# A change to a kernel

A Trainium2 kernel in raw Bass for eight cores. Each change is traced through the code before it is run; then its result is given, and at the end why.

## The inputs

From the reference program:

~~~python
kernel_name = 'mk_seq_postln_d1_jaxref_1024_f1c22a'
~~~

The reference program's inputs, by name, type and shape, before any split over the cores:

~~~text
L0_attn_src: float32 [2, 8192, 1024]
L0_attn_ln1_g: float32 [1024]
L0_attn_ln1_b: float32 [1024]
L0_attn_ln2_g: float32 [1024]
L0_attn_ln2_b: float32 [1024]
L0_attn_W1: float32 [1024, 4096]
L0_attn_b1: float32 [4096]
L0_attn_W2: float32 [4096, 1024]
L0_attn_b2: float32 [1024]
L0_ffn_Wg: float32 [8, 1024]
L0_ffn_bg: float32 [8]
L0_ffn_w1: float32 [8, 2048, 1024]
L0_ffn_w2: float32 [8, 1024, 1024]
~~~

## The kernel

This version passes the check below. Parts that the changes do not touch are left out, as marked.

~~~python
import numpy as np
import ml_dtypes
import concourse.bass as bass
import concourse.mybir as mybir
from concourse.bass_utils import run_bass_kernel_spmd
F32 = mybir.dt.float32
BF16 = mybir.dt.bfloat16
I32 = mybir.dt.int32
U32 = mybir.dt.uint32
AF = mybir.ActivationFunctionType
ALU = mybir.AluOpType
AX = mybir.AxisListType
NCORES = 8
T = 2048
HALO = 256
TH = T + 2 * HALO
D = 1024
DC = 8
H = 16
S = 8192
DFF = 4096
NHC = DFF // 128
NT = T // 128
NKT = TH // 128
NB = NT // 2
E = 8
MDFF = 2048
LN_EPS = 1e-5
CAP = 640
CT = CAP // 128
CH = CAP // 2
NSLOT = E * CAP
ROW = 1088
BIG = 4096.0
W_CT = 512
W_F = 520
W_S = 528
W_T = 536
PRE = (1, 4)
NOS = 5
SBUF_BASE = 16512
SBUF_END = 229376 - 64
class Ctr:
    def __init__(self, nc, name):
        self.h = nc.alloc_semaphore(name)
        self.n = 0
    def inc(self, instr, k=1):
        instr.then_inc(self.h, k)
        self.n += k
        return (self.h, self.n)
    def now(self):
        return (self.h, self.n)
class Bump:
    def __init__(self, lo, hi):
        self.at, self.hi = lo, hi
    def take(self, nbytes):
        o = (self.at + 31) // 32 * 32
        self.at = o + nbytes
        assert self.at <= self.hi, (self.at, self.hi)
        return o
class Builder:
# ... lines 62 to 64 left out
        self.te, self.ve, self.se, self.sy, self.ge = nc.tensor, nc.vector, nc.scalar, nc.sync, nc.gpsimd
# ... lines 66 to 75 left out
    def wait(self, eng, *toks):
        for tok in toks:
            if tok is None:
                continue
            h, n = tok
            key = (eng.engine, id(h))
            if self.seen.get(key, 0) >= n:
                continue
            self.seen[key] = n
            eng.wait_ge(h, n)
    def dram(self):
        nc = self.nc
        def ext(name, shape, dt=F32):
            return nc.dram_tensor(name, shape, dt, kind="ExternalInput").ap()
# ... lines 90 to 100 left out
        self.d_sut = ext("sut", [128, 128], BF16)
        self.d_vones = ext("vones", [128, NKT], BF16)
        self.d_misc = ext("misc", [128, 48])
        self.d_out = nc.dram_tensor("out", [T, D], F32, kind="ExternalOutput").ap()
        self.d_y = nc.dram_tensor("y_d", [T, D], F32, kind="Internal").ap()
        self.d_acc = nc.dram_tensor("acc_d", [T, D], F32, kind="Internal").ap()
        self.d_pw1 = nc.dram_tensor("pw1_d", [len(PRE), 128, DC, MDFF], BF16, kind="Internal").ap()
        self.d_pw2 = nc.dram_tensor("pw2_d", [len(PRE), 128, DC, D], BF16, kind="Internal").ap()
        self.d_xg = nc.dram_tensor("xg_d", [NSLOT, ROW // 2], I32, kind="Internal").ap()
    def sbuf(self):
        nc = self.nc
        def at(name, shape, dt, off):
            return nc.alloc_sbuf_tensor_at(name, shape, dt, offset=off).ap()
        cb = Bump(SBUF_BASE, SBUF_BASE + 4352)
        def con(name, shape, dt):
            n = int(np.prod(shape[1:])) * (2 if dt == BF16 else 4)
            return at(name, shape, dt, cb.take(n))
# ... lines 118 to 125 left out
        self.MISC = con("misc_s", [128, 48], F32)
        self.VONES = con("vones_s", [128, NKT], BF16)
        self.CTALL = con("ctall_s", [128, NT, E], F32)
        self.NEGM = con("negm_s", [128, 1], F32)
        self.MROW = con("mrow_s", [128, 1], F32)
# ... lines 131 to 162 left out
        RO = W2O + 65536
# ... lines 164 to 172 left out
        RA = nb.at
# ... lines 174 to 179 left out
        self.ES = at("es", [128, 4, 1280], BF16, x.take(4 * 2560))
        self.TMP = at("tmpa", [128, 2, 256], F32, x.take(2 * 1024))
        self.ONESF = at("onesf_s", [1, 128], F32, x.take(512))
        self.IDENTF = at("identf_s", [128, 128], F32, x.take(512))
# ... lines 184 to 192 left out
        self.SB = [at(f"sb{k}", [128, D], F32, b.take(4096)) for k in range(2)]
        assert u3 + 4096 + 2 * 2176 + 2048 <= sfo and b.at <= sfo + 4 * 4096
        b.at = sfo + 4 * 4096
        self.UT = at("ut", [128, DC, 256], BF16, b.take(4096))
# ... lines 197 to 223 left out
        self.PS = nc.alloc_psum_tensor("ps", [128, 8, 512], F32).ap()
        self.PSB = self.PS.bitcast(BF16)
    def sems(self):
        nc = self.nc
        self.sT, self.sV, self.sS, self.sP = (Ctr(nc, "s_" + x) for x in "tvsp")
        self.cC = Ctr(nc, "c_const")
        self.cI = Ctr(nc, "c_ident")
# ... lines 231 to 252 left out
    def preload_set(self, name):
        from concourse.hw_specs import get_activation_tables
        names = list(get_activation_tables(self.nc.m.arch).keys())
        self.se.add_instruction(mybir.InstLoadActFuncSet(
            name=self.nc.get_next_instruction_name(), act_func_set_id=names.index(name),
            ins=[], outs=[]))
    def stats(self, k, src):
        ve, sV = self.ve, self.sV
        ve.bn_stats(self.ST[k][:, 0:6], src[:, 0:512])
        self.wait(ve, sV.inc(ve.bn_stats(self.ST[k][:, 6:12], src[:, 512:1024])))
        self.wait(ve, sV.inc(ve.bn_aggr(self.MV[k], self.ST[k])))
        return sV.inc(ve.tensor_scalar_add(self.VE[k], self.MV[k][:, 1:2], LN_EPS))
    def rstd(self, k, v_ve):
        self.wait(self.ge, v_ve)
        return self.sP.inc(self.ge.tensor_tensor(self.RS[k], self.VE[k], self.MH, ALU.pow))
    def key_blocks(self, kts, hp, n, bank, col):
        mm = None
        for x, kt in enumerate(kts):
            for j in range(n):
                c = col + 128 * (n * x + j)
                mm = self.te.matmul(self.PSB[:, bank, c:c + 128], self.VTOK[:, kt % 7, hp + j, 1:129], self.IDENT,
                                    is_transpose=True, start=True, stop=True)
        return self.sT.inc(mm)
    def key_copy(self, eng, ctr, kts, hp, n, bank, col, *toks):
        self.wait(eng, *toks)
        k = len(kts)
        dst = self.SRCB[:, kts[0] % 7:kts[0] % 7 + k, hp:hp + n, :]
        src = self.PSB[:, bank, col:col + 128 * n * k].rearrange("p (k c n) -> p k c n", k=k, c=n)
        return ctr.inc(eng.tensor_copy(dst, src) if eng is self.ve else eng.copy(dst, src))
    def load_sf(self, kt, *free):
        sy = self.sy
        self.wait(sy, *free)
        self.sf_tok[kt] = self.cSF[kt % 7].inc(
            sy.dma_start(out=self.SF[:, kt % 7], in_=self.d_srcP[128 * kt:128 * kt + 128, :]), 16)
    def build_v(self, kt, *free):
        ge, sl = self.ge, kt % 7
        self.wait(ge, *free)
        self.wait(ge, self.sf_tok[kt], self.v_const)
        ge.tensor_copy(self.VTOK[:, sl, :, 0:130:129], self.VONES[:, kt:kt + 1].unsqueeze(1).broadcast_to([128, 8, 2]))
        self.vt_tok[kt] = self.sP.inc(ge.tensor_copy(
            self.VTOK[:, sl, :, 1:129], self.SF[:, kt % 7].rearrange("p (c n) -> p c n", c=8)))
    def load_w(self, i):
        if i < 8:
            r = self.d_w1.rearrange("(c p) n -> p c n", p=128)
            self.w1_tok = self.cW1.inc(self.ge.dma_start(out=self.W1[:, i, :], in_=r[:, i, :]), 16)
        else:
            j = 4 * (i - 8)
            r = self.d_w2.rearrange("(c p) n -> p c n", p=128)
            g = max(0, i - 13)
            self.w2_tok[g] = self.cW2[g].inc(self.ge.dma_start(out=self.W2[:, j:j + 4, :], in_=r[:, j:j + 4, :]), 16)
    def prologue(self):
        te, ve, se, sy, ge = self.te, self.ve, self.se, self.sy, self.ge
        self.k_tok, self.sf_tok, self.vt_tok, self.w2_tok = {}, {}, {}, {}
        rows = self.d_srcP[0:640, :].rearrange("(k p) n -> p k n", p=128)
        PARTS = ((0, 2), (2, 4), (4, 8))
        def load_part(x):
            lo, hi = (128 * h for h in PARTS[x])
            return self.cF[x].inc(sy.dma_start(out=self.SF[:, 0:5, lo:hi], in_=rows[:, :, lo:hi]), 16)
        d_f = [load_part(0)]
        v_ident = self.cI.inc(sy.dma_start(out=self.IDENT, in_=self.d_ident), 16)
        d_f.append(load_part(1))
        self.cC.inc(sy.dma_start(out=self.VONES, in_=self.d_vones), 16)
        self.v_const = self.cC.inc(sy.dma_start(out=self.TRI, in_=self.d_tri), 16)
        d_f.append(load_part(2))
        for kt in range(5):
            self.sf_tok[kt] = d_f[2]
        for kt in (5, 6):
            self.load_sf(kt)
        def cast(eng, ctr, x, k0, k1):
            h0, h1 = PARTS[x]
            self.wait(eng, d_f[x])
            return ctr.inc(eng.tensor_copy(
                self.VTOK[:, k0:k1, h0:h1, 1:129],
                self.SF[:, k0:k1, 128 * h0:128 * h1].rearrange("p k (c n) -> p k c n", n=128)))
        ve.memset(self.ONESF, 1.0)
        ve.memset(self.ONESB, 1.0)
        ve.memset(self.MH, -0.5)
        ve.memzero(self.CZ)
        ve.memset(self.CO, 1.0)
        v_a = cast(ve, self.sV, 0, 0, 3)
        p_a = cast(ge, self.sP, 0, 3, 5)
        self.wait(ve, v_ident)
        v_id = self.sV.inc(ve.tensor_copy(self.IDENTF, self.IDENT))
        self.preload_set("exp_and_others")
        p_b = cast(ge, self.sP, 1, 0, 5)
        self.wait(ge, self.v_const)
        p_one = self.sP.inc(ge.tensor_copy(self.VTOK[:, 0:5, :, 0:130:129],
                                           self.VONES[:, 0:5].unsqueeze(2).unsqueeze(3).broadcast_to([128, 5, 8, 2])))
        self.va_tok = (v_a, p_one)
        for kt in range(5):
            self.vt_tok[kt] = cast(ge, self.sP, 2, kt, kt + 1)
        for kt in (7, 8):
            self.load_sf(kt, v_a, self.vt_tok[kt - 7])
        self.build_v(5)
        self.wait(te, v_a, v_ident)
        t0 = self.key_blocks((0, 1, 2), 0, 2, 0, 0)
        self.wait(te, p_a)
        t1 = self.key_blocks((3, 4), 0, 2, 1, 0)
        k_a = (self.key_copy(se, self.sS, (0, 1, 2), 0, 2, 0, 0, t0), self.key_copy(ve, self.sV, (3, 4), 0, 2, 1, 0, t1))
        self.wait(te, *k_a)
        t = self.sT.inc(te.matmul(self.PS[:, 5, :], self.SRCB[0:64, 2, 0, :], self.SRCB[0:64, 0:4, 0, :],
                                  start=True, stop=True))
        self.wait(te, p_b)
        t0 = self.key_blocks((0, 1, 2), 2, 2, 6, 0)
        t1 = self.key_blocks((3, 4), 2, 2, 7, 0)
        self.wait(ve, t)
        v_m = self.sV.inc(ve.tensor_reduce(self.MROW, self.PS[:, 5, :], AX.X, ALU.max))
        self.k_b = (self.key_copy(se, self.sS, (0, 1, 2), 2, 2, 6, 0, t0),
                    self.key_copy(ve, self.sV, (3, 4), 2, 2, 7, 0, t1))
        def offset():
            self.wait(te, v_m, v_id)
            t = self.sT.inc(te.matmul(self.PS[0:1, 5, 0:128], self.MROW, self.IDENTF, is_transpose=True,
                                      start=True, stop=True))
            self.wait(ve, t)
            v = self.sV.inc(ve.tensor_reduce(self.MROW[0:1, :], self.PS[0:1, 5, 0:128], AX.X, ALU.max))
            self.wait(te, v)
            t = self.sT.inc(te.matmul(self.PS[:, 5, 0:1], self.ONESF, self.MROW[0:1, :], start=True, stop=True))
            self.wait(ve, t)
            return self.sV.inc(ve.tensor_scalar(self.NEGM, self.PS[:, 5, 0:1], -1.0, 24.0, ALU.mult, ALU.add))
        self.offset = offset
    def attention(self):
        te, ve, se, sy, ge = self.te, self.ve, self.se, self.sy, self.ge
        sT, sV, sS, sP = self.sT, self.sV, self.sS, self.sP
        PS, ES = self.PS, self.ES
        NU = NT * 8
        t_qk, t_pv, s_ex, v_mk, v_ev, t_kb = {}, {}, {}, {}, {}, {}
        self.wait(ve, self.v_const)
        tri = self.TRI.unsqueeze(1).broadcast_to([128, 2, 2, 128])
        def qk(n):
            i, hp = divmod(n, 8)
            b0 = 3 * (n % 2)
            if i == 0 and hp in (2, 4):
                self.wait(te, *(self.k_b if hp == 2 else self.k_c))
            if i > 0:
                self.wait(te, self.k_tok[i + 4, hp])
            if n >= 2:
                self.wait(te, s_ex[n - 2])
            mm = t_e4 = None
            for j, hf in ((4, 0), (1, 1), (0, 0), (2, 1), (1, 0), (3, 1), (2, 0), (4, 1), (3, 0), (0, 1)):
                col = 896 * hf + 128 * j
                if (j, hf) == (0, 1):
                    self.wait(te, t_e4)
                mm = te.matmul(PS[:, b0 + col // 512, col % 512:col % 512 + 128],
                               self.SRCB[64 * hf:64 * hf + 64, (i + j) % 7, hp, :],
                               self.SRCB[64 * hf:64 * hf + 64, (i + 2) % 7, hp, :],
                               start=True, stop=True)
                if t_e4 is None:
                    t_e4 = sT.inc(mm)
            t_qk[n] = sT.inc(mm)
        def ex(n):
            b0 = 3 * (n % 2)
            self.wait(se, t_qk[n])
            if n >= 4:
                self.wait(se, t_pv[n - 4])
            src = bass.AP(PS.tensor, PS.offset + 512 * b0, [[4096, 128], [896, 2], [1, 640]])
            s_ex[n] = sS.inc(se.activation(ES[:, n % 4, :].rearrange("p (h k) -> p h k", h=2), src, AF.Exp,
                                           bias=self.NEGM))
        def second_half(x):
            kts = ((0, 1), (2, 3), (4,))[x]
            self.wait(te, self.vt_tok[4], *(self.k_b if x == 0 else self.k_c))
            t = self.key_blocks(kts, 4, 4, 7, 0)
            self.k_c = (self.key_copy(ve, sV, kts, 4, 4, 7, 0, t),)
        def key_part(n):
            i, hp = divmod(n, 8)
            kt = i + 5
            if hp % 2 or kt >= NKT:
                return
            h0, nk = ((0, 0), (0, 3), (3, 3), (6, 2))[hp // 2] if i == 0 else (hp, 2)
            if nk:
                self.wait(te, self.vt_tok[kt])
                t_kb[group(n)] = h0, nk, self.key_blocks((kt,), h0, nk, 6 + group(n) % 2, 520)
        def mask(n):
            self.wait(ve, s_ex[n])
            e = bass.AP(ES.tensor, ES.offset + (n % 4) * 1280, [[5120, 128], [640, 2], [512, 2], [1, 128]])
            v_mk[n] = sV.inc(ve.tensor_mul(e, e, tri))
        def group(n):
            i, hp = divmod(n, 8)
            return 4 * i + hp // 2
        def pv(n):
            i, hp = divmod(n, 8)
            g = group(n)
            bank = 6 + g % 2
            if i == 0 and hp == 0:
                self.wait(te, *self.va_tok, *self.k_b)
            if i > 0 or hp == 4:
                self.wait(te, self.vt_tok[i + 4])
            if hp % 2 == 0 and g >= 2:
                self.wait(te, v_ev[g - 2])
            if g == 1:
                self.wait(te, *self.k_c)
            key_part(n)
            self.wait(te, v_mk[n])
            mm = None
            for hf in range(2):
                c0 = 130 * (hp % 2) + 65 * hf
                for j in range(5):
                    mm = te.matmul(PS[:, bank, c0:c0 + 65],
                                   ES[:, n % 4, 640 * hf + 128 * j:640 * hf + 128 * j + 128],
                                   self.VTOK[:, (i + j) % 7, hp, 65 * hf:65 * hf + 65],
                                   start=(j == 0), stop=(j == 4))
            t_pv[n] = sT.inc(mm)
        def load_consts():
            for out, in_ in ((self.SUT, self.d_sut), (self.B1T, self.d_b1T), (self.MISC, self.d_misc),
                             (self.WG, self.d_wgT.rearrange("(c p) e -> p c e", p=128)),
                             (self.BG, self.d_bg.broadcast_to([128, E]))):
                self.c2_tok = self.cG1.inc(sy.dma_start(out=out, in_=in_), 16)
            self.cG1.inc(sy.dma_start(out=self.G1, in_=self.d_rows[0:1, :].broadcast_to([128, D])), 16)
            self.g1_tok = self.cG1.inc(sy.dma_start(out=self.B1, in_=self.d_rows[1:2, :].broadcast_to([128, D])), 16)
        def evict(n):
            i, hp = divmod(n, 8)
            if hp % 2 == 0:
                return
            g = group(n)
            bank, k, nh = 6 + g % 2, g % 2, 4
            h0 = 2 * (hp - 1)
            self.wait(ve, t_pv[n])
            if g in t_kb:
                b0, nk, tok = t_kb[g]
                tok = self.key_copy(ve, sV, (i + 5,), b0, nk, bank, 520, tok)
                for h in range(b0, b0 + nk):
                    self.k_tok[i + 5, h] = tok
            base, pairs = PS.offset + 512 * bank, nh // 2
            sums = bass.AP(PS.tensor, base, [[4096, 128], [130, pairs], [129, 2]])
            vals = bass.AP(PS.tensor, base + 1, [[4096, 128], [130, pairs], [64, 2], [1, 64]])
            rd = self.RD[k][:, 0:nh].rearrange("p (c h) -> p c h", h=2)
            self.wait(ve, sV.inc(ve.reciprocal(rd, sums)))
            tmp = self.TMP[:, k, 0:64 * nh].rearrange("p (c h d) -> p c h d", h=2, d=64)
            v_ev[g] = sV.inc(ve.tensor_mul(tmp, vals, rd.unsqueeze(3).broadcast_to([128, pairs, 2, 64])))
            self.wait(ve, v_ev[g], self.sf_tok[i + 2], self.vt_tok[i + 2])
            y = self.SF[:, (i + 2) % 7, 64 * h0:64 * (h0 + nh)]
            v = sV.inc(ve.tensor_add(y, y, self.TMP[:, k, 0:64 * nh]))
            if hp == 7:
                self.wait(sy, v)
                self.ys_tok[i] = self.cYS[i % 3].inc(
                    sy.dma_start(out=self.d_y[128 * i:128 * i + 128, :], in_=self.SF[:, (i + 2) % 7]), 16)
                if i == 0:
                    load_consts()
                if i >= 1 and i + 8 < NKT:
                    self.load_sf(i + 8, self.ys_tok[i - 1])
                if i in (3, 4):
                    self.load_u(i - 3)
                if i == 13:
                    self.load_u(2, self.vt_tok[NKT - 1])
        self.ys_tok = {}
        self.u_tok, self.p_r1, self.v_u, self.s_ub, self.t_ut, self.s_ut = {}, {}, {}, {}, {}, {}
        self.x_bank3 = None
        prep = {}
        for t in (0, 1):
            for x, go in enumerate(self.prep_steps(t)):
                prep[NU - 44 + 16 * t + 3 * x] = go
        for n in range(NU + 3):
            if n in (2, 3, 4):
                second_half(n - 2)
            if n < NU:
                if n != 1:
                    qk(n)
                if n == 0:
                    v_negm = self.offset()
                    self.wait(te, v_negm)
                    self.wait(se, v_negm)
                    qk(1)
                ex(n)
            if 0 <= n - 1 < NU:
                mask(n - 1)
            if 0 <= n - 2 < NU:
                pv(n - 2)
            if 0 <= n - 3 < NU:
                evict(n - 3)
            if n in prep:
                prep[n]()
            if n % 8 == 2 and n < NU and n // 8 + 6 < NKT:
                i = n // 8
                self.build_v(i + 6, t_pv[8 * i - 1] if i >= 1 else None)
            if n % 8 == 3 and n // 8 < 14:
                self.load_w(n // 8)
            if n == NU - 10:
                self.prep_cast(0, ge, sP)
            if n == NU - 4:
                self.prep_cast(1, ge, sP, self.ys_tok[11])
            if n == NU:
                self.wait(te, s_ex[NU - 2])
                for t in (0, 1):
                    self.prep_ut(t, self.vt_tok[NKT - 1], bank=2 - t)
        self.t_attn = t_pv[NU - 1]
        self.s_attn = s_ex[NU - 1]
        self.v_attn = sV.now()
    def load_u(self, t, *free):
        sy = self.sy
        self.wait(sy, self.ys_tok[t], *free)
        self.u_tok[t] = self.cU[t % 4].inc(sy.dma_start(out=self.U[t % 4], in_=self.d_y[128 * t:128 * t + 128, :]), 16)
    def load_sb(self, t, *free):
        sy = self.sy
        self.wait(sy, *free)
        self.sbl_tok[t] = self.cSB[t % 2].inc(
            sy.dma_start(out=self.SB[t % 2], in_=self.d_srcP[HALO + 128 * t:HALO + 128 * t + 128, :]), 16)
    def add_sb(self, t):
        ve = self.ve
        self.wait(ve, self.sbl_tok[t], self.g2_tok)
        self.v_sba[t] = self.sV.inc(ve.tensor_add(self.SB[t % 2], self.SB[t % 2], self.B2L))
    def prep_steps(self, t):
        ve, sV = self.ve, self.sV
        k, u = t % 2, self.U[t % 4]
        def half(x):
            self.wait(ve, self.u_tok[t])
            self.v_bs = sV.inc(ve.bn_stats(self.ST[k][:, 6 * x:6 * x + 6], u[:, 512 * x:512 * x + 512]))
        def moments():
            self.wait(ve, self.v_bs)
            self.wait(ve, sV.inc(ve.bn_aggr(self.MV[k], self.ST[k])))
            self.p_r1[t] = self.rstd(k, sV.inc(ve.tensor_scalar_add(self.VE[k], self.MV[k][:, 1:2], LN_EPS)))
        def centre():
            self.wait(ve, self.g1_tok)
            self.v_c1 = sV.inc(ve.scalar_tensor_tensor(u, u, self.MV[k][:, 0:1], self.G1, ALU.subtract, ALU.mult))
        def scale():
            self.wait(ve, self.v_c1, self.p_r1[t])
            self.v_u[t] = sV.inc(ve.scalar_tensor_tensor(u, u, self.RS[k], self.B1, ALU.mult, ALU.add))
        return [lambda: half(0), lambda: half(1), moments, centre, scale]
    def prep(self, t):
        for go in self.prep_steps(t):
            go()
    def prep_cast(self, t, eng=None, ctr=None, *free):
        eng, ctr = eng or self.se, ctr or self.sS
        self.wait(eng, self.v_u[t], self.t_ut.get(t - 1), self.vt_tok[NKT - 1], *free)
        dst, src = self.UBF1 if t == 1 else self.UBF, self.U[t % 4]
        self.s_ub[t] = ctr.inc(eng.copy(dst, src) if eng is self.se else eng.tensor_copy(dst, src))
    def transpose8(self, src, *toks, bank=3):
        te = self.te
        self.wait(te, *toks)
        if bank == 3:
            self.wait(te, self.x_bank3)
        mm = None
        for dc in range(DC):
            mm = te.matmul(self.PSB[:, bank, 128 * dc:128 * dc + 128], src[:, 128 * dc:128 * dc + 128], self.IDENT,
                           is_transpose=True, start=True, stop=True)
        return self.sT.inc(mm)
    def prep_ut(self, t, *free, bank=3):
        se = self.se
        self.t_ut[t] = self.transpose8(self.UBF1 if t == 1 else self.UBF, self.s_ub[t], bank=bank)
        self.wait(se, self.t_ut[t], *free)
        c = 128 * (t % 2)
        self.s_ut[t] = self.sS.inc(
            se.copy(self.UT[:, :, c:c + 128], self.PSB[:, bank, :].rearrange("p (c n) -> p c n", c=DC)))
        if bank == 3:
            self.x_bank3 = self.s_ut[t]
    def post(self, t):
        ve, se, sy, sV = self.ve, self.se, self.sy, self.sV
        k, u = 2 + t % 2, self.U[t % 4]
        b = 4 + 2 * (t % 2)
        self.wait(ve, self.t_f2[t], self.s_ub[t])
        self.v_f2[t] = sV.inc(ve.tensor_add(u, u, self.PS[:, b:b + 2, :].rearrange("p b n -> p (b n)")))
        self.wait(ve, self.v_f2[t])
        p = self.rstd(k, self.stats(k, u))
        self.wait(ve, sV.inc(ve.scalar_tensor_tensor(u, u, self.MV[k][:, 0:1], self.G2, ALU.subtract, ALU.mult)))
        self.wait(ve, p, self.v_sba[t])
        self.v_sb[t] = sV.inc(ve.scalar_tensor_tensor(u, u, self.RS[k], self.SB[t % 2], ALU.mult, ALU.add))
        self.wait(ve, self.v_sb[t])
        p = self.rstd(k, self.stats(k, u))
        self.wait(ve, p)
        self.v_x1[t] = sV.inc(ve.tensor_scalar(u, u, self.MV[k][:, 0:1], self.RS[k], ALU.subtract, ALU.mult))
        self.wait(sy, self.v_x1[t])
        self.ac_tok[t] = self.cAC[t % 4].inc(sy.dma_start(out=self.d_acc[128 * t:128 * t + 128, :], in_=u), 16)
        if t + 2 < NT:
            self.load_sb(t + 2, self.v_sb[t])
    def hi_cast(self, t):
        se = self.se
        self.wait(se, self.v_x1[t], self.sc_tok.get(t - 2), self.xi_tok if t % 2 else None)
        self.s_hi[t] = self.sS.inc(se.copy(self.HI[t % 2][:, 0:D], self.U[t % 4]))
    def low(self, t):
        ve = self.ve
        self.wait(ve, self.s_hi[t], self.t_lo.get(t - 1))
        self.v_lo[t] = self.sV.inc(ve.tensor_sub(self.LO, self.U[t % 4], self.HI[t % 2][:, 0:D]))
    def gate_hi(self, t):
        se = self.se
        tok = self.transpose8(self.HI[t % 2], self.s_hi[t])
        self.wait(se, tok, self.t_glo.get(t - 1))
        self.x_bank3 = self.s_ht[t] = self.sS.inc(
            se.copy(self.HT, self.PSB[:, 3, :].rearrange("p (c n) -> p c n", c=DC)))
    def gate_lo(self, t):
        te, se = self.te, self.se
        self.wait(te, self.s_ht[t], self.v_cum.get(t - 1))
        mm = None
        for dc in range(DC):
            mm = te.matmul(self.PS[:, 2, 0:16], self.HT[:, dc, :], self.WGC[:, dc, :], start=(dc == 0), stop=False)
        t_h = self.sT.inc(mm)
        self.t_lo[t] = tok = self.transpose8(self.LO, self.v_lo[t])
        self.wait(se, tok, t_h)
        self.x_bank3 = self.s_lt[t] = self.sS.inc(
            se.copy(self.HT, self.PSB[:, 3, :].rearrange("p (c n) -> p c n", c=DC)))
    def gate_mm(self, t):
        te, ve, se, sV = self.te, self.ve, self.se, self.sV
        g, PS = self.G, self.PS
        self.wait(te, self.s_lt[t])
        mm = None
        for dc in range(DC):
            mm = te.matmul(PS[:, 2, 0:8], self.HT[:, dc, :], self.WGC[:, dc, 0:8], start=False, stop=(dc == DC - 1))
        self.t_glo[t] = self.sT.inc(mm)
        w = lambda ins: self.wait(ve, sV.inc(ins))
        iota = self.MISC[:, 0:16].rearrange("p (a e) -> p a e", a=2)
        self.wait(ve, self.t_glo[t])
        w(ve.tensor_add(g["l1"], PS[:, 2, 8:16], self.BG))
        w(ve.tensor_add(g["lg"], PS[:, 2, 0:8], g["l1"]))
        w(ve.max(g["srt"], g["lg"]))
        sV.inc(ve.tensor_sub(g["df"], g["srt"][:, 1:2], g["srt"][:, 0:1]))
        v_df = sV.now()
        self.wait(se, v_df)
        s_ex = self.sS.inc(se.activation(g["ex"], g["df"], AF.Exp))
        w(ve.max_index(g["ix"], g["srt"], g["lg"]))
        w(ve.tensor_copy(g["ixf"], g["ix"][:, 0:2]))
        w(ve.tensor_tensor(g["oh"], iota, g["ixf"].unsqueeze(2).broadcast_to([128, 2, E]), ALU.is_equal))
        v_ind = sV.inc(ve.tensor_add(g["ind"], g["oh"][:, 0, :], g["oh"][:, 1, :]))
        sV.inc(ve.tensor_tensor(g["mm"][:, 0:1], g["ixf"][:, 0:1], g["ixf"][:, 1:2], ALU.min))
        w(ve.tensor_tensor(g["mm"][:, 1:2], g["ixf"][:, 0:1], g["ixf"][:, 1:2], ALU.max))
        w(ve.tensor_tensor(g["ohm"], iota, g["mm"].unsqueeze(2).broadcast_to([128, 2, E]), ALU.is_equal))
        hii = self.HII[t % 2]
        hif = hii.bitcast(F32)
        self.wait(ve, self.sc_tok.get(t - 2), self.xi_tok if t % 2 else self.v_hi0)
        sV.inc(ve.tensor_scalar(hii[:, W_F:W_F + 16].rearrange("p (a e) -> p a e", a=2), g["ohm"],
                                self.MISC[:, 32 + t:33 + t], BIG, ALU.mult, ALU.add))
        sV.inc(ve.tensor_scalar(hii[:, W_T:W_T + 1], self.MISC[:, 32 + t:33 + t], BIG, None, ALU.add))
        self.wait(ve, s_ex)
        w(ve.tensor_scalar_add(g["df"], g["ex"], 1.0))
        w(ve.reciprocal(g["w"][:, 0:1], g["df"]))
        w(ve.tensor_mul(g["w"][:, 1:2], g["ex"], g["w"][:, 0:1]))
        w(ve.tensor_mul(g["ow"], g["oh"], g["w"].unsqueeze(2).broadcast_to([128, 2, E])))
        w(ve.tensor_add(self.CTALL[:, t, :], g["ow"][:, 0, :], g["ow"][:, 1, :]))
        sV.inc(ve.tensor_copy(hif[:, W_CT:W_CT + 8], self.CTALL[:, t, :]))
        self.v_ind[t] = v_ind
    def gate_cnt(self, t):
        te, ve, ge, sV = self.te, self.ve, self.ge, self.sV
        g, PS = self.G, self.PS
        hii = self.HII[t % 2]
        w = lambda ins: self.wait(ve, sV.inc(ins))
        self.wait(te, self.v_ind[t])
        te.matmul(PS[:, 2, 16:24], self.SUT, g["ind"], start=True, stop=True)
        t_c = self.sT.inc(te.matmul(PS[:, 2, 24:32], self.ONESB, g["ind"], start=False, stop=True,
                                    skip_group_check=True))
        self.wait(ve, t_c)
        w(ve.tensor_add(g["sl"], PS[:, 2, 16:24], self.BASEC))
        self.v_cum[t] = sV.inc(ve.tensor_add(self.BASEC, PS[:, 2, 24:32], self.BASEC))
        w(ve.tensor_mul(g["so"], g["oh"], g["sl"].unsqueeze(1).broadcast_to([128, 2, E])))
        w(ve.tensor_reduce(g["sf"], g["so"], AX.X, ALU.add))
        v_si = sV.inc(ve.tensor_copy(self.SI[t % 2], g["sf"]))
        self.wait(ge, v_si, self.s_hi[t], self.xi_tok)
        for a in range(2):
            self.sc_tok[t] = self.cSC[t % 2].inc(ge.indirect_dma_start(
                out=self.d_xg, out_offset=bass.IndirectOffsetOnAxis(ap=self.SI[t % 2][:, a:a + 1], axis=0),
                in_=hii, in_offset=None, bounds_check=self.r_slot, oob_is_err=False), 16)
    def ffn(self):
        te, ve, se, sy, ge = self.te, self.ve, self.se, self.sy, self.ge
        sT, sV, sS = self.sT, self.sV, self.sS
        self.sbl_tok, self.v_sba, self.t_f2 = {}, {}, {}
        self.v_f2, self.v_sb, self.v_x1, self.ac_tok, self.s_hi, self.v_lo = {}, {}, {}, {}, {}, {}
        self.t_lo, self.s_ht, self.s_lt, self.t_glo, self.v_ind, self.v_cum, self.sc_tok = {}, {}, {}, {}, {}, {}, {}
        self.x_bank3 = self.s_attn
        after_a = (self.t_attn, self.s_attn, self.v_attn)
        last_ys = tuple(self.ys_tok[i] for i in range(NT - 3, NT))
        self.wait(se, self.t_attn, self.c2_tok)
        self.wait(ge, *after_a)
        for e in (ve, sy):
            self.wait(e, *after_a)
        self.load_w(14)
        self.load_w(15)
        self.cB2.inc(sy.dma_start(out=self.B2F, in_=self.d_rows[4:5, :].broadcast_to([3, D])), 16)
        for e in (ve, sy):
            self.wait(e, *last_ys)
        self.load_sb(0)
        for o, r in ((self.G2, 2), (self.B2L, 3)):
            self.g2_tok = self.cG2.inc(sy.dma_start(out=o, in_=self.d_rows[r:r + 1, :].broadcast_to([128, D])), 16)
        self.load_sb(1)
        sV.inc(ve.memset(self.HII[0], 0))
        self.v_hi0 = sV.now()
        sV.inc(ve.memset(self.HII[1][:, 0:W_F], 0))
        v_in = sV.inc(ve.memset(self.HII[1][:, W_F:ROW // 2], int(BIG)))
        self.wait(ve, self.c2_tok)
        ve.tensor_copy(self.BASEC, self.MISC[:, 24:32])
        self.wait(ve, sV.inc(ve.tensor_copy(self.WGC[:, :, 0:E], self.WG)))
        sV.inc(ve.scalar_tensor_tensor(self.WGC[:, :, E:2 * E], self.WGC[:, :, 0:E], -1.0, self.WG,
                                       ALU.mult, ALU.add))
        lo = self.LO[0:3, :]
        self.wait(ve, self.cB2.now())
        for k in range(3):
            self.wait(ve, sV.inc(ve.tensor_copy(lo, self.B2F)))
            m = self.MISC[0:3, 16 + k:17 + k]
            if k == 0:
                sV.inc(ve.tensor_scalar(self.B2R, lo, m, None, ALU.mult))
            else:
                sV.inc(ve.scalar_tensor_tensor(self.B2R, lo, m, self.B2R, ALU.mult, ALU.add))
            self.wait(ve, sV.inc(ve.tensor_sub(self.B2F, self.B2F, lo)))
        v_b2 = sV.now()
        self.load_u(3, v_b2)
        def clear_lists():
            self.wait(se, v_in)
            self.xi_tok = self.cXI.inc(se.dma_start(
                out=self.d_xg.rearrange("(t p) c -> p t c", p=128),
                in_=self.HII[1].unsqueeze(1).broadcast_to([128, NSLOT // 128, ROW // 2])), 16)
        self.wait(te, self.w1_tok)
        precast = self.precast_list()
        s_h = {}
        for b in range(NB):
            ta, tb = 2 * b, 2 * b + 1
            pa, pb = ta - 2, tb - 2
            na, nb = ta + 2, tb + 2
            more = b + 1 < NB
            self.wait(te, self.s_ut[ta], self.s_ut[tb])
            for hc in range(NHC):
                n = b * NHC + hc
                bank = n % 2
                if n >= 2:
                    self.wait(te, s_h[n - 2])
                mm = None
                for dc in range(DC):
                    mm = te.matmul(self.PS[:, bank, 0:256], self.W1[:, dc, 128 * hc:128 * hc + 128], self.UT[:, dc, :],
                                   start=(dc == 0), stop=(dc == DC - 1))
                t1 = sT.inc(mm)
                self.wait(se, t1)
                s_h[n] = sS.inc(se.activation(self.HQ[:, hc, :], self.PS[:, bank, 0:256], AF.Relu,
                                              bias=self.B1T[:, hc:hc + 1]))
                self.t_f1end = t1
                if b == 0 and hc == 26:
                    clear_lists()
                if b > 0:
                    if hc == 0:
                        self.post(pb)
                    if hc == 1:
                        self.gate_hi(pa)
                    if hc == 4:
                        self.gate_lo(pa)
                    if hc == 10:
                        self.gate_mm(pa)
                    if hc == 12:
                        self.hi_cast(pb)
                    if hc == 14:
                        self.gate_cnt(pa)
                        self.low(pb)
                    if hc == 15:
                        self.gate_hi(pb)
                    if hc == 18:
                        self.gate_lo(pb)
                    if hc == 21:
                        self.gate_mm(pb)
                    if hc == 25:
                        self.gate_cnt(pb)
                    if hc == 28:
                        self.add_sb(ta)
                        self.add_sb(tb)
                    if hc == 26:
                        for go in precast[2 * b - 2:2 * b]:
                            go()
                    if more and hc == 2:
                        self.load_u(na, self.ac_tok[pa], self.s_hi[pa], self.v_lo[pa])
                    if more and hc == 15:
                        self.load_u(nb, self.ac_tok[pb], self.s_hi[pb], self.v_lo[pb])
                if more and hc == 22:
                    self.prep(na)
            self.wait(te, self.w2_tok[0], v_b2, self.v_attn)
            if not more:
                self.early_expert_loads()
            for k, t in enumerate((ta, tb)):
                if t >= 2:
                    self.wait(te, self.v_f2[t - 2])
                if k == 1:
                    if b == 0:
                        self.add_sb(0)
# ... lines 815 to 820 left out
                for hc in range(NHC):
                    self.wait(te, s_h[b * NHC + hc], self.w2_tok[max(0, hc // 4 - 5)])
                    for hf in range(2):
                        mm = te.matmul(self.PS[:, 4 + 2 * k + hf, :], self.HQ[:, hc, 128 * k:128 * k + 128],
                                       self.W2[:, hc, 512 * hf:512 * hf + 512], start=False, stop=(hc == NHC - 1))
                    if more and k == 0:
                        if hc == 2:
                            self.prep_cast(na)
# ... lines 829 to 835 left out
                    if k == 1:
                        if hc == 22:
                            self.hi_cast(ta)
                            self.low(ta)
                        if not more and hc == 25:
                            self.gate_hi(ta)
                        if not more and hc == 28:
                            self.gate_lo(ta)
                self.t_f2[t] = sT.inc(mm)
        ta, tb = NT - 2, NT - 1
        self.post(tb)
        self.gate_mm(ta)
# ... lines 848 to 853 left out
        self.gate_cnt(tb)
        self.t_f2end = self.t_f2[NT - 1]
    def early_expert_loads(self):
        self.e1_tok, self.e2_tok = {}, {}
        for go in self.load_w1e(0, self.t_f1end):
            go()
    def precast_list(self):
        ge = self.ge
        def part(x, w, lo, hi):
            def go():
                src, dst = ((self.d_mw1, self.d_pw1), (self.d_mw2, self.d_pw2))[w]
                self.pw_tok[x] = self.cPW[x].inc(ge.dma_start(
                    out=dst[x][:, lo:hi, :],
                    in_=src[PRE[x]].rearrange("(c p) n -> p c n", p=128)[:, lo:hi, :]), 16)
            return go
# ... lines 869 to 875 left out
        te, ve, se, sy, ge = self.te, self.ve, self.se, self.sy, self.ge
        sV = self.sV
# ... lines 878 to 898 left out
        def part(c):
            def go():
                self.wait(self.ge, *free)
                self.e1_tok[e] = self.cD1[e % 2].inc(self.ge.dma_start(
                    out=self.W1E[e % 2][:, c:c + 2, :],
                    in_=self.d_mw1[e].rearrange("(c p) n -> p c n", p=128)[:, c:c + 2, :]), 16)
            return go
        return [part(c) for c in (0, 2, 4, 6)]
    def load_w2e(self, e, *free):
        if e in PRE:
            self.wait(self.sy, self.pw_tok[PRE.index(e)], *free)
            self.e2_tok[e] = self.cE2[e % 2].inc(
                self.sy.dma_start(out=self.W2E[e % 2], in_=self.d_pw2[PRE.index(e)]), 16)
            return
        self.wait(self.ge, *free)
        self.e2_tok[e] = self.cD2[e % 2].inc(self.ge.dma_start(
            out=self.W2E[e % 2], in_=self.d_mw2[e].rearrange("(c p) n -> p c n", p=128)), 16)
    def sparse(self):
        te, ve, se, sy, ge = self.te, self.ve, self.se, self.sy, self.ge
        sT, sV, sS, sP = self.sT, self.sV, self.sS, self.sP
        PS, PSB = self.PS, self.PSB
        xg_tok, ga_tok, gs_tok, os_tok = {}, {}, {}, {}
        t_xt, s_xt, t_w1, t_w2, v_y, v_o = {}, {}, {}, {}, {}, {}
        end_b = (self.t_f2end, self.v_cum[NT - 1], self.s_lt[NT - 1], self.sc_tok[NT - 1], self.sc_tok[NT - 2],
                 *(self.ac_tok[t] for t in range(NT - 4, NT)))
        def load_xg(e, *free):
            self.wait(sy, *free)
            xg_tok[e] = self.cXG[e % 2].inc(sy.dma_start(
                out=self.XGI[e % 2],
                in_=self.d_xg[CAP * e:CAP * e + CAP, :].rearrange("(t p) c -> p t c", p=128)), 16)
# ... lines 929 to 941 left out
        def transposes(e, t):
# ... lines 943 to 946 left out
            self.wait(te, xg_tok[e], *ring_b[r])
            if e == 0 and t == 0:
                self.wait(te, *end_b)
            if t == 0 and e >= 2:
                self.wait(te, t_w1[e - 2])
            mm = None
# ... lines 953 to 956 left out
            xt, src = self.XT[e % 2][:, :, 128 * t:128 * t + 128], PSB[:, bank, :].rearrange("p (c n) -> p c n", c=DC)
            if e == 0 and t % 2:
                self.wait(ve, t_xt[e, t])
                s_xt[e, t] = sV.inc(ve.tensor_copy(xt, src))
# ... lines 961 to 969 left out
        for e in range(E):
            k = e % 2
            for t in range(CT):
# ... lines 973 to 977 left out
                if gi >= 8:
                    self.wait(ge, gs_tok[gi - 8], v_o.get(gi - 8))
                ga_tok[gi] = self.cGA[sl].inc(ge.indirect_dma_start(
                    out=self.GA[sl], out_offset=None, in_=self.d_acc,
                    in_offset=bass.IndirectOffsetOnAxis(ap=self.XGI[k][:, t, W_T:W_T + 1], axis=0),
                    bounds_check=self.r_tok, oob_is_err=False), 16)
            if e >= 1 and e + 1 < E and e + 1 not in PRE:
                self.load_w2e(e + 1, t_w2[e - 1, CT - 1])
            self.wait(te, self.e1_tok[e], *(s_xt[e, t] for t in range(CT)))
            for j in range(DC):
# ... lines 988 to 1011 left out
                self.wait(ve, s_sg[n], tu)
                if j == 0 and e >= 1:
                    self.wait(ve, t_w2[e - 1, CT - 1])
                v_a[n] = sV.inc(ve.tensor_mul(self.AB[:, j, :].rearrange("p (x n) -> p x n", x=2),
# ... lines 1016 to 1021 left out
            for t in range(CT):
# ... lines 1023 to 1039 left out
                v_y[gi] = sV.inc(ve.scalar_tensor_tensor(
                    ga, PS[:, ba:ba + 2, :].rearrange("p b n -> p (b n)"), self.XGF[k][:, t, W_CT + e:W_CT + e + 1], ga,
                    ALU.mult, ALU.add))
                ring_a[ra] = [v_y[gi]]
                self.wait(ve, v_y[gi])
# ... lines 1045 to 1049 left out
                if e > 0:
                    q = gi % 4
                    p_r = self.rstd(q, self.stats(q, ga))
                    def finish(gi=gi, sl=sl, q=q, p_r=p_r, k=k, t=t, e=e):
                        o = gi % NOS
                        self.wait(ve, p_r, os_tok.get(gi - NOS))
                        v_o[gi] = sV.inc(ve.tensor_scalar(self.OS[o], self.GA[sl], self.MV[q][:, 0:1], self.RS[q],
                                                          ALU.subtract, ALU.mult))
                        self.wait(ge, v_o[gi])
                        os_tok[gi] = self.cOS[o].inc(ge.indirect_dma_start(
                            out=self.d_out, out_offset=bass.IndirectOffsetOnAxis(ap=self.XGI[k][:, t, W_S + e:W_S + e + 1], axis=0),
                            in_=self.OS[o], in_offset=None, bounds_check=self.r_tok, oob_is_err=False), 16)
# ... lines 1062 to 1068 left out
            if e + 2 < E:
                if e + 2 in PRE:
                    self.load_w2e(e + 2, t_w2[e, CT - 1])
                load_xg(e + 2, t_xt[e, CT - 1], v_y[CT * e + CT - 1],
                        *(gs_tok[CT * e + t] for t in range(CT)), *(os_tok.get(CT * e + t) for t in range(CT)))
        for c in self.cOS:
            self.wait(ge, c.now())
        for c in self.cGS:
            self.wait(ge, c.now())
    def dense(self):
        nc = self.nc
        te, ve, se, sy, ge = self.te, self.ve, self.se, self.sy, self.ge
        fT, fV, fS, fP = (Ctr(nc, "f_" + x) for x in "tvsp")
        fD, fO = Ctr(nc, "f_d"), Ctr(nc, "f_o")
        PS, PSB = self.PS, self.PSB
        end_b = (self.t_f1end, self.t_f2end, self.v_cum[NT - 1], self.s_lt[NT - 1],
                 *(self.sc_tok[t] for t in (NT - 2, NT - 1)),
                 *(self.ac_tok[t] for t in range(NT - 4, NT)))
        for eng in (te, ve, se, sy, ge):
            self.wait(eng, *end_b)
# ... lines 1089 to 1091 left out
        for c in range(4):
# ... lines 1093 to 1109 left out
            for e in range(E):
# ... lines 1111 to 1131 left out
                for t in range(4):
# ... lines 1133 to 1142 left out
                    v_end = fV.inc(ve.scalar_tensor_tensor(
                        y, PS[:, 2:4, :].rearrange("p b n -> p (b n)"), self.CTALL[:, 4 * c + t, e:e + 1], y,
                        ALU.mult, ALU.add))
                    self.wait(ve, v_end)
            for t in range(4):
# ... lines 1148 to 1158 left out
_NC_CACHE = {}
def get_nc():
    if "nc" not in _NC_CACHE:
        _NC_CACHE["nc"] = Builder().nc
    return _NC_CACHE["nc"]
def make_inputs(core, X):
# ... lines 1165 to 1170 left out
    inside = (np.arange(TH) + t0 - HALO >= 0) & (np.arange(TH) + t0 - HALO < S)
    vones = inside.reshape(NKT, 128).T.astype(np.float32).astype(bf)
    k = np.arange(128)[:, None]
    q = np.arange(128)[None, :]
    tri = np.stack([(k >= q), (k <= q)], axis=1).astype(np.float32).astype(bf)
    misc = np.zeros((128, 48), np.float32)
    misc[:, 0:16] = np.tile(np.arange(8), 2)[None, :]
# ... lines 1178 to 1198 left out
def kernel(**inputs):
    nc = get_nc()
    in_maps = [make_inputs(c, inputs) for c in range(NCORES)]
    res = run_bass_kernel_spmd(nc, in_maps, core_ids=list(range(NCORES)))
    out = np.empty((2, S, D), np.float32)
    for c in range(NCORES):
        b, t0 = c // 4, 2048 * (c % 4)
        out[b, t0:t0 + T] = np.asarray(res.results[c]["out"])
    return out
~~~

## The check

Each version is built for the chip and then run in the instruction-level simulator with its race detector on. The run must end, and the outputs must be finite and agree with the reference within bounds. A version can fail by a data race, a semaphore race, a deadlock, NaN or inf, wrong values, a read of memory that it has not written, or a refusal by the build. The simulator fills memory that was never written with NaN and refuses most reads of bytes that still belong to an earlier tile.

## Change 1, to the kernel above

~~~diff
--- before.py
+++ after.py
@@ -375,7 +375,7 @@
         sT, sV, sS, sP = self.sT, self.sV, self.sS, self.sP
         PS, ES = self.PS, self.ES
         NU = NT * 8
-        t_qk, t_pv, s_ex, v_mk, v_ev, t_kb = {}, {}, {}, {}, {}, {}
+        t_qk, t_pv, s_ex, v_mk, v_ev, t_kb, p_ad = {}, {}, {}, {}, {}, {}, {}
         self.wait(ve, self.v_const)
         tri = self.TRI.unsqueeze(1).broadcast_to([128, 2, 2, 128])
         def qk(n):
@@ -476,11 +476,12 @@
             vals = bass.AP(PS.tensor, base + 1, [[4096, 128], [130, pairs], [64, 2], [1, 64]])
             rd = self.RD[k][:, 0:nh].rearrange("p (c h) -> p c h", h=2)
             self.wait(ve, sV.inc(ve.reciprocal(rd, sums)))
+            self.wait(ve, p_ad.get(g - 2))
             tmp = self.TMP[:, k, 0:64 * nh].rearrange("p (c h d) -> p c h d", h=2, d=64)
             v_ev[g] = sV.inc(ve.tensor_mul(tmp, vals, rd.unsqueeze(3).broadcast_to([128, pairs, 2, 64])))
-            self.wait(ve, v_ev[g], self.sf_tok[i + 2], self.vt_tok[i + 2])
             y = self.SF[:, (i + 2) % 7, 64 * h0:64 * (h0 + nh)]
-            v = sV.inc(ve.tensor_add(y, y, self.TMP[:, k, 0:64 * nh]))
+            self.wait(ge, v_ev[g], self.sf_tok[i + 2])
+            v = p_ad[g] = sP.inc(ge.tensor_tensor(y, y, self.TMP[:, k, 0:64 * nh], ALU.add))
             if hp == 7:
                 self.wait(sy, v)
                 self.ys_tok[i] = self.cYS[i % 3].inc(
@@ -500,7 +501,7 @@
         for t in (0, 1):
             for x, go in enumerate(self.prep_steps(t)):
                 prep[NU - 44 + 16 * t + 3 * x] = go
-        for n in range(NU + 3):
+        for n in range(NU + 4):
             if n in (2, 3, 4):
                 second_half(n - 2)
             if n < NU:
@@ -514,16 +515,16 @@
                 ex(n)
             if 0 <= n - 1 < NU:
                 mask(n - 1)
-            if 0 <= n - 2 < NU:
-                pv(n - 2)
             if 0 <= n - 3 < NU:
-                evict(n - 3)
+                pv(n - 3)
+            if 0 <= n - 4 < NU:
+                evict(n - 4)
             if n in prep:
                 prep[n]()
-            if n % 8 == 2 and n < NU and n // 8 + 6 < NKT:
+            if n % 8 == 3 and n < NU and n // 8 + 6 < NKT:
                 i = n // 8
                 self.build_v(i + 6, t_pv[8 * i - 1] if i >= 1 else None)
-            if n % 8 == 3 and n // 8 < 14:
+            if n % 8 == 4 and n // 8 < 14:
                 self.load_w(n // 8)
             if n == NU - 10:
                 self.prep_cast(0, ge, sP)
@@ -536,6 +537,7 @@
         self.t_attn = t_pv[NU - 1]
         self.s_attn = s_ex[NU - 1]
         self.v_attn = sV.now()
+        self.p_attn = p_ad[4 * NT - 1]
     def load_u(self, t, *free):
         sy = self.sy
         self.wait(sy, self.ys_tok[t], *free)
@@ -706,7 +708,7 @@
         after_a = (self.t_attn, self.s_attn, self.v_attn)
         last_ys = tuple(self.ys_tok[i] for i in range(NT - 3, NT))
         self.wait(se, self.t_attn, self.c2_tok)
-        self.wait(ge, *after_a)
+        self.wait(ge, *after_a, self.p_attn)
         for e in (ve, sy):
             self.wait(e, *after_a)
         self.load_w(14)
~~~

### Trace

1. The diff in order.
 - `p_ad` joins the token dictionaries.
 - `evict`: a Vector wait on `p_ad.get(g - 2)` goes in front of the TMP multiply. The Vector wait on `v_ev[g]`, `sf_tok`, `vt_tok` goes away. The add into SF moves to GpSimd, waits on `v_ev[g]` and `sf_tok[i+2]`, and increments sP.
 - The loop runs to NU+4 = 132 trips; `pv` lags by 3 and `evict` by 4.
 - `build_v` moves to n%8==3 and `load_w` to n%8==4.
 - `self.p_attn = p_ad[63]`, and the GpSimd wait at the start of `ffn` gains it.

2. Legality of the moved add. `ge.tensor_tensor(y, y, TMP, ALU.add)` has three F32 SBUF operands of [128, 256]. The Trainium skill's GPSIMD page forbids PSUM only, and TMP and SF are SBUF. `rstd` already uses this call form. The PSUM operands stay with `reciprocal` and `tensor_mul` on Vector. Legal.

3. Are all tokens made before they are named?
 - `ex(n)` asks for `t_pv[n-4]`. At n=4 that is pv(0), issued at n=3. At n=127 it is pv(123), issued at n=126.
 - `pv(m)`, even hp, asks for `v_ev[g-2]`, made by evict(m-3) at trip m+1; pv(m) is at trip m+3.
 - `build_v(i+6, t_pv[8i-1])` at trip 8i+3: pv(8i-1) was at 8i+2.
 - `qk(8)` asks for `k_tok[5,0]`, set in evict(3) at trip 7. qk(11) asks for `k_tok[5,3]`, evict(5) at trip 9. qk(14) asks for `k_tok[5,6]`, evict(7) at trip 11. For later blocks, `k_tok[i+5,hp]` is set at trip 8i+hp+5 (hp even) and used at 8i+8+hp.
 - `load_u(2, self.vt_tok[NKT-1])` runs in evict(111) at trip 115; build_v(19) is at trip 107.
 - `prep_cast(1, ..., self.ys_tok[11])` at 124; evict(95) was at trip 99.
 - `load_u(0)` is at trip 35 and prep begins at 84. The last pv is at trip 130 and the last evict at 131, inside range(132).
 No key is missing.

4. Can the engines wait in a ring, now that GpSimd waits for Vector and Vector for GpSimd? Every wait names a token from an instruction emitted earlier, by step 3, and `p_ad[g-2]` is emitted two groups before its reader. Each engine queue follows emission order, so emission order satisfies all waits. GpSimd's build_v(i+6) stands after adds whose `v_ev` needs at most t_pv[8i-2]'s era, and itself needs t_pv[8i-1], whose own waits are on older builds. `sf_tok[9]` comes from evict(15), trip 19, and build_v(9) is at 27. No ring.

5. ES slots. There are four, n%4. exp(n) overwrites what pv(n-4) reads, and `self.wait(se, t_pv[n - 4])` orders that. The longer lag costs slack only. S banks 0-2 and 3-5 keep `s_ex[n-2]`.

6. Banks 6 and 7 at the start. `second_half(0..2)` at trips 2, 3, 4 fills bank 7. pv(0), now at trip 3, writes bank 6 after `self.k_b`. pv(2), the first use of bank 7, is at trip 5 and waits on `self.k_c` from second_half(2). Closed. A key copy out of column 520 precedes `v_ev[g]` on the same sV count, so pv of g+2 is behind it.

7. TMP. Vector writes TMP[k] for group g, GpSimd reads it, Vector rewrites it at g+2. The read is behind `self.wait(ge, v_ev[g], ...)`, and the rewrite behind `p_ad.get(g - 2)`; for g=0 and 1 it is None, with nothing to protect. Both directions are ordered.

8. Does the dropped Vector wait on `v_ev[g]` leave RD[k] open? The multiply of g reads RD[k] and the reciprocal of g+2 writes it. Vector waits on t_pv of group g+2 first, and the Tensor engine had waited on `v_ev[g]` before that group's matmuls. The ordering survives through the Tensor engine. The wait between reciprocal and multiply is still there, as the Vector page's warning on same-engine reads after writes asks.

9. SF readers against the new GpSimd write. The dropped `vt_tok[i+2]` protected the cast's reads.
 - i=0, g=0 writes SF slot 2, columns 0-255. The Vector cast `v_a` read those; it incremented sV before `v_ev[0]`, so reaching that count includes it.
 - g=1, columns 256-511: read by `p_b`, which precedes `p_one`, and pv(0) waited on va_tok.
 - g=2 and 3: pv(4) waited on `vt_tok[4]`, whose sP count includes vt_tok[2].
 - i≥1: pv waited on `vt_tok[i+4]`, whose count includes vt_tok[i+2].
 So completion is established, not just queue order. The Q7 warning about partitions of another core does not arise either, since these elementwise operations stay in their partitions.

10. SF store and refill. At hp==7 `self.wait(sy, v)` waits for the sP count of that block's fourth add, which counts the three before it. The refill load_sf(i+8) overwrites slot (i+1)%7 after `ys_tok[i-1]`, whose store read kt=i+1 after its adds. The add's own input is covered by `sf_tok[i+2]`.

11. VTOK: build_v(i+6) overwrites slot (i-1)%7, last read by block i-1, and t_pv[8i-1] is that block's last. SRCB slot (i+5)%7 is written by evict of block i; its old contents were used by qk of block i-2, long before that t_pv.

12. After attention: who may overwrite TMP or SF while GpSimd still adds? GpSimd's load_w(14) and (15) wait for `self.p_attn`. Sync issues B2F after having waited on p_ad[63] for the final store. Vector's writes such as HII follow `last_ys`, which includes all adds. Scalar waits on t_attn and `c2_tok` and then writes HQ. Could HQ lie over TMP? The placement lines in sbuf are left out, so no fault can be read from them; even before the change Scalar had no direct wait for TMP's last reader, then a Vector add. UT begins at sfo+16384, SF slot 4, which at the end holds kt=18: not an add target (the last are kt 15, 16, 17).

13. prep_ut at n=128 uses banks 2 and 1 after `s_ex[126]`; scores of 127 are in banks 3-5. pv(126) and pv(127), issued afterwards, use bank 7. The ge casts at 118 and 124 stand behind adds emitted earlier and keep their explicit waits. load_w keeps following build_v, n=4 after n=3, up to load_w(13) at n=108.

14. Weighing. The sum is the same fp32 addition, so values should hold. The riskiest new access is the GpSimd read of TMP against Vector's reuse two groups later, closed by `self.wait(ve, p_ad.get(g - 2))`; next comes the end of attention, closed by `p_attn` and by the store waits. What remains is the unseen SBUF placement against Scalar's first HQ write. The forecast is a pass.

Verdict before the run: it passes the check (chance of passing: 90 in 100).

### Result

The version passed the check. It also gave the right result on a Trainium2 chip.

## Why change 1 passed

A near version failed with a data race:

~~~text
RaceCondition: Single-core race (core 0)
WRITE(w2_s_102) without proper synchronization with prior op READ(tmpa_110) which is Pool instruction #123, but this WRITE is only synchronized with Pool instructions through #122. The current op is SDMA packets on SWDGE queue 0 (qPoolDynamic) engines 0,1,2,3,4,5,6,7,8,9,10,11,12,13,14,15 (#15 on engine 0).
Prior Instruction I-4530 :  PL TensorTensor out=[dt.float32@sf_108_set+3584:[[7168, 128], [1, 256]]] in=[dt.float32@sf_108_set+3584:[[7168, 128], [1, 256]], dt.float32@tmpa_110_set:[[512, 128], [1, 256]]] op=AluOpType.add  update:S[s_p]++1
[cut]
~~~

From that version to this one:

~~~diff
--- before.py
+++ after.py
@@ -538,4 +538,5 @@
         self.s_attn = s_ex[NU - 1]
         self.v_attn = sV.now()
+        self.p_attn = p_ad[4 * NT - 1]
     def load_u(self, t, *free):
         sy = self.sy
@@ -708,5 +709,5 @@
         last_ys = tuple(self.ys_tok[i] for i in range(NT - 3, NT))
         self.wait(se, self.t_attn, self.c2_tok)
-        self.wait(ge, *after_a)
+        self.wait(ge, *after_a, self.p_attn)
         for e in (ve, sy):
             self.wait(e, *after_a)
~~~

The change moves the last reader of `self.TMP` from Vector to GpSimd, so `after_a` no longer covers it. `self.v_attn = sV.now()` includes the Vector wait on `p_ad.get(g - 2)`, which for group 63 is `p_ad[61]`. Adds 62 and 63 remain uncovered.

GpSimd then issues `self.load_w(14)` and `self.load_w(15)`, DMAs into W2. Issuing them from the queue that holds the adds does not make the adds complete. `self.wait(ge, *after_a, self.p_attn)` closes this: `p_attn` is the sP count after add 63, which includes add 62.

The near version lacks exactly that token. Its message names a write to `w2_s_102` against a Pool read of `tmpa_110`, #123, synchronized only through #122. The SF offset 3584 is slot 3, column 512, and the TMP operand is half 0; at the end of attention that is block 15, group 62, one past the `p_ad[61]` that Vector vouches for. The message thus shows W2 sharing bytes with TMP.

Before the change the last reader was a Vector add, counted in `v_attn`. Inside the loop, `self.wait(ve, p_ad.get(g - 2))` protects TMP's reuse; removing it was not run.

The deciding rule, that the engine issuing a DMA that overwrites a buffer must know the compute instructions that read it complete, comes from the message and the code's semaphores.

The trace in hindsight. The forecast was right. Step 12 decided it, with `self.wait(ge, *after_a, self.p_attn)` ahead of `load_w(14)`; step 7 closed reuse inside the loop.

Step 4 is false where it says the earlier adds need "at most t_pv[8i-2]'s era". At trip 8i+3, `evict(8i-1)` is emitted before `build_v(i+6)`, so they need `t_pv[8i-1]`. The absence of a ring stands, since pv(8i-1) was emitted at trip 8i+2.

Step 12 left HQ over TMP open because the placement in `sbuf` is left out. The pass shows no race reported there, but not where HQ lies. The near message settles only that W2 overlaps TMP.

To carry over. When a buffer's last reader moves to another engine, check every phase-end token that covered the old reader, and add the new reader's final count before a DMA reuses those bytes, even a DMA issued from the new reader's own queue.
